# A change to a kernel

A Trainium2 kernel in raw Bass. Each change is traced through the code before it is run; then its result is given, and at the end why.

## The kernel

This version passes the check below. Parts that the changes do not touch are left out, as marked.

~~~python
from contextlib import ExitStack
import concourse.bass as bass
from concourse import mybir
F32 = mybir.dt.float32
F32R = mybir.dt.float32r
ALU = mybir.AluOpType
ACT = mybir.ActivationFunctionType
AX = mybir.AxisListType
P = 128
EPS = 1e-5
ROWS = [6, 6, 6, 6, 6, 5, 5] * 2
EXTRA = 7
THIRD = 40
CPX = 800
class Slot:
    def __init__(self, k, tiles, lag, nt):
        self.k = k
        self.a = k < nt
        self.turn = 1 <= k <= nt
        self.c = lag <= k < nt + lag
        self.c_next = lag <= k + 1 < nt + lag
        self.load_next = k + 1 < nt
# ... lines 23 to 25 left out
        self.kc = k - lag
        self.pc = self.kc % 2
        self.kn = self.kc + 1
# ... lines 29 to 31 left out
        self.next_is_first = self.c_next and self.kn % tiles == 0
        self.nb = self.b - 1
        self.phase = self.t if self.b >= 1 and self.t <= lag - tiles and self.nb < nt // tiles else None
def haar_block(nc, x, fusion_w, fusion_b, bn1_g, bn1_b, bn1_m, bn1_v, sa_w, ca_w1, ca_w2,
               proj_w, proj_b, bn2_g, bn2_b, bn2_m, bn2_v, out):
    B, C, H, W = x.shape
    H2, W2 = H // 2, W // 2
    CT = C // P
    TILES = len(ROWS)
    LAG = TILES + EXTRA
    NT = B * TILES
    RMAX = max(ROWS)
    PXM = RMAX * W2
    XPM = 4 * PXM
    NPX = H2 * W2
    RINGPX = 3 * THIRD * W2
    NCH = NPX // CPX
    HID = ca_w1.shape[0]
    OC = proj_w.shape[0]
    NB = OC // P
    KS = sa_w.shape[2]
    PAD = KS // 2
    NK = 2 * KS
    GROUP = 32
    RING = 4
    FIRST = [sum(ROWS[:t]) for t in range(TILES)]
# ... lines 58 to 61 left out
    map_dram = nc.dram_tensor("map_scratch", [2, NPX], F32, kind="Internal").ap()
    sig_dram = nc.dram_tensor("sig_scratch", [1, NPX], F32, kind="Internal").ap()
    def px_of(k):
        return ROWS[k % TILES] * W2
    def ring_px(b, px, n):
        half, rest = divmod(px, THIRD * W2)
        at = (2 * b + half) % 3 * THIRD * W2 + rest
        return slice(at, at + n)
    def ring(k):
        b, t = divmod(k, TILES)
        return ring_px(b, FIRST[t] * W2, px_of(k))
    def dram(v, k, i):
        b, t = divmod(k, TILES)
        return v[b, i, :, 4 * FIRST[t] * W2:4 * (FIRST[t] + ROWS[t]) * W2]
    with ExitStack() as ctx:
        def sb(name, shape, dt=F32):
            return ctx.enter_context(nc.sbuf_tensor(name, shape, dt))
        def sem(name):
            return ctx.enter_context(nc.semaphore(name))
        fused = sb("fused", [P, CT, RINGPX])
# ... lines 82 to 84 left out
        xre = sb("xre", [P, RING, XPM])
        wf_hi = sb("wf_hi", [P, CT, 4, C], F32R)
        wf_lo = sb("wf_lo", [P, CT, 4, C], F32R)
        wp_hi = sb("wp_hi", [P, CT, OC], F32R)
        wp_lo = sb("wp_lo", [P, CT, OC], F32R)
        y_hi = sb("y_hi", [P, 2, CT, PXM], F32R)
        y_lo = sb("y_lo", [P, 2, CT, PXM], F32R)
        relu = sb("relu", [P, 2, PXM])
        sd = sb("sd", [P, 2, 2 * PXM])
        sm = sb("sm", [P, PXM])
        sigb = sb("sigb", [P, CPX])
        maps = sb("maps", [H2, 2, W2 + 2 * PAD])
        band = sb("band", [H2, NK, H2])
        sig = sb("sig", [H2, W2])
        ident = sb("ident", [P, P])
        blockmax = sb("blockmax", [P, NPX // GROUP])
        blocksum = sb("blocksum", [P, NPX // GROUP])
# ... lines 102 to 112 left out
        pool = sb("pool", [P, CT, 2])
        hid = sb("hid", [HID, 2])
        hid_sum = sb("hid_sum", [HID, 1])
        ch = sb("ch", [P, CT])
        across_all = sigb[0:NPX // GROUP // 2, 0:4 * GROUP].rearrange("p (m h j) -> p m h j", m=2, h=2)
        gates = [sigb[:, :], xre[:, RING - 1, 0:CPX]]
        mx = sd[:, 0, 0:PXM]
        turned = sd[:, 1, 0:PXM]
        turned_sum = sd[:, 0, PXM:2 * PXM]
        turned_last = sigb[:, 4 * GROUP:4 * GROUP + PXM]
        eye_pad = relu[0:W2, 0, 0:W2 + 2 * PAD]
        taps = relu[0:W2, 1, 0:NK * KS]
        cell = xin
        y_last = sd[:, 1, 0:PXM]
        last_gate = [v[:, :, :].rearrange("p a b -> p (a b)").bitcast(F32)[:, 0:NPX // 2] for v in (x_lo, x_hi)]
        stage = fused[:, 1, 2 * THIRD * W2:3 * THIRD * W2]
        stage2 = fused[:, 0, 2 * THIRD * W2:3 * THIRD * W2]
        fw = stage[:, 0:CT * 4 * C].rearrange("p (t q c) -> p t q c", t=CT, q=4)
        fh = xre[:, :, :].rearrange("p a b -> p (a b)")[:, 0:CT * 4 * C].rearrange("p (t q c) -> p t q c", t=CT, q=4)
        pw = stage2[:, 0:NB * C].rearrange("p (t c) -> p t c", t=NB)
# ... lines 133 to 137 left out
        pp = [ctx.enter_context(nc.psum_tensor(f"pp{j}", [P, 512], F32)) for j in range(4)]
        pfs = ctx.enter_context(nc.psum_tensor("pfs", [P, 1024], F32))
        pf = [pfs[:, j * 512:(j + 1) * 512] for j in range(2)]
        pm = ctx.enter_context(nc.psum_tensor("pm", [P, 1024], F32))
# ... lines 142 to 176 left out
        xhi_ready = [sem(f"xhi_ready{i}") for i in range(CT)]
        xlo_ready = [sem(f"xlo_ready{i}") for i in range(CT)]
        x_used0 = sem("x_used0")
        f_psum = sem("f_psum")
        f_ready = sem("f_ready")
        mx_ready = sem("mx_ready")
        turned_ready = sem("turned_ready")
        blockmax_ready = sem("blockmax_ready")
        sm_ready = sem("sm_ready")
        sum_turned = sem("sum_turned")
        blocksum_ready = sem("blocksum_ready")
        across_psum = sem("across_psum")
        across_ready = sem("across_ready")
        map_stored = sem("map_stored")
        map_landed = sem("map_landed")
        conv_psum = sem("conv_psum")
# ... lines 193 to 203 left out
        hi_ready = sem("hi_ready")
        lo_ready = sem("lo_ready")
        y_ready = sem("y_ready")
        lo_pool = sem("lo_pool")
        p_psum = sem("p_psum")
        r_ready = sem("r_ready")
        sd_ready = sem("sd_ready")
        cell_ready = sem("cell_ready")
# ... lines 212 to 215 left out
        LL, LH, HL, HH = range(4)
        GATED = {2: (0, 1), 3: (2, 3), 4: (4, 5), 5: (6, 7)}
        LAST = LAG - TILES
        def other(k):
            return 3 <= k < LAG and k % 2 == 1
        def before(k):
            return max((j for j in range(max(k - 3, 0), k) if other(j) == other(k)), default=-1)
        def bank(k, o):
            return (pp if other(k) else pf)[o]
        def need(eng, s, value):
            if value > 0:
                eng.wait_ge(s, value)
        slots = [Slot(k, TILES, LAG, NT) for k in range(NT + LAG)]
        def pairs(i, k):
            return xin[:, i, 0:4 * px_of(k)].rearrange("p (z w s) -> p s z w", w=W2, s=2)
        def halves(v, i, k):
            return v[:, i, 0:4 * px_of(k)].rearrange("p (s z w) -> p s z w", s=2, w=W2)
        def adding(kc, i):
            return kc + LAG < NT or kc + LAG - NT in GATED
        def plain_upto(g):
            return sum(not adding(*divmod(n, 2)) for n in range(g + 1))
        def span_of(k):
            t = k % TILES
            block = FIRST[t] * W2 // GROUP
            return block, block * GROUP, (FIRST[t] + ROWS[t]) * W2 - block * GROUP
        THREE = 2 * (NT - LAG)
        home = [g % 3 for g in range(THREE)]
        tail_homes = [3] + home[-3:]
        home += [tail_homes[g % 4] for g in range(2 * LAG)]
        def turns(g):
            return sum(home[n] == home[g] for n in range(g))
        def uses(g, by_dma):
            return sum(home[n] == home[g] and adding(*divmod(n, 2)) == by_dma for n in range(g + 1))
        def pooled(kc):
            return kc + LAG - 1 >= NT
        def lowers(kc):
            return sum(1 if pooled(n) else CT for n in range(kc + 1))
        def wait_lower(eng, kc):
            eng.wait_ge(lo_ready, lowers(kc))
            if pooled(kc):
                eng.wait_ge(lo_pool, kc + LAG - NT)
        block = ctx.enter_context(nc.Block())
        @block.sync
        def _(sp):
            sp.dma_start(fw, fusion_w.rearrange("(t p) (q c) -> p t q c", p=P, q=4)).then_inc(w_landed, 16)
            for i, v in enumerate((fusion_b, bn1_g, bn1_b, bn1_m, bn1_v)):
                sp.dma_start(vrows[i * CT:(i + 1) * CT, :], v.rearrange("(t p) -> t p", p=P)).then_inc(v_landed, 16)
# ... lines 263 to 265 left out
            for i in range(CT):
                sp.dma_start(xin[:, i, 0:4 * px_of(0)], dram(x_v, 0, i)).then_inc(x_landed[i], 16)
            sp.dma_start(pw, proj_w.rearrange("(t p) c -> p t c", p=P)).then_inc(pw_landed, 16)
            sp.dma_start(m1, ca_w1).then_inc(mlp_landed, 16)
# ... lines 270 to 273 left out
            def load_x(k, i):
                sp.wait_ge(xlo_ready[i], k)
                sp.dma_start(xin[:, i, 0:4 * px_of(k)], dram(x_v, k, i)).then_inc(x_landed[i], 16)
            def load_residual(kc, i):
                g = 2 * kc + i
                if g == 0:
                    sp.wait_ge(wf_psum, 4)
                need(sp, stored[home[g]], 16 * turns(g))
                if g == THREE:
                    sp.wait_ge(mult_done, CT * NCH * (NT // TILES - 1))
                sp.dma_start(xre[:, home[g], 0:4 * px_of(kc)], dram(x_v, kc, i)).then_inc(xre_landed[home[g]], 16)
            def store(kc, i):
                g = 2 * kc + i
                if adding(kc, i):
                    sp.wait_ge(x_added[home[g]], 16 * uses(g, True))
                else:
                    sp.wait_ge(x_summed, plain_upto(g))
                sp.dma_start(dram(out_v, kc, i), xre[:, home[g], 0:4 * px_of(kc)]).then_inc(stored[home[g]], 16)
            def load_sig(s, c):
                if c == 0:
                    sp.wait_ge(sig_stored, 16 * (s.nb + 1))
                need(sp, mult_done, CT * (NCH * s.nb + max(c - 1, 0)))
                sp.dma_start(gates[c % 2], sig_dram[:, c * CPX:(c + 1) * CPX].to_broadcast([P, CPX])
                             ).then_inc(sigb_landed[c % 2], 16)
            def store_sig(s):
                need(sp, mult_done, CT * NCH * s.nb)
                sp.wait_ge(sig_ready, s.nb + 1)
                sp.dma_start(sig_dram.rearrange("o (h w) -> (o h) w", w=W2), sig[:, :]).then_inc(sig_stored, 16)
            def body(s):
                if s.phase in GATED and s.a:
                    if GATED[s.phase][0] == 0:
                        load_sig(s, 0)
                    load_sig(s, GATED[s.phase][1])
                if s.load_second:
                    load_x(s.k + 2, 0)
                if s.c and not s.c_is_first:
                    store(s.kc - 1, 1)
                if s.c_next and not adding(s.kn, 0):
                    load_residual(s.kn, 0)
                if s.phase in GATED and s.a and GATED[s.phase][1] + 1 < NCH:
                    load_sig(s, GATED[s.phase][1] + 1)
                if s.load_second:
                    load_x(s.k + 2, 1)
                if s.phase == 0:
                    sp.wait_ge(across_ready, 2 * (s.nb + 1))
                    for m in range(2):
                        sp.dma_start(map_dram[m:m + 1, :].rearrange("o (h p j) -> (o p) h j", h=2, j=GROUP),
                                     across_all[:, m, :, :]).then_inc(map_stored, 16)
                if s.phase == 1 and s.a:
                    store_sig(s)
                if s.c:
                    store(s.kc, 0)
                if s.c_next and not adding(s.kn, 1):
                    load_residual(s.kn, 1)
                if s.phase == 0:
                    sp.wait_ge(map_stored, 32 * (s.nb + 1))
                    need(sp, conv_psum, s.nb)
                    sp.dma_start(maps[:, :, PAD:PAD + W2], map_dram.rearrange("m (h w) -> h m w", w=W2)
                                 ).then_inc(map_landed, 16)
                if s.phase == 1 and not s.a:
                    store_sig(s)
                    for i in range(CT):
                        sp.wait_ge(xlo_ready[i], NT)
                    sp.wait_ge(f_psum, CT * NT)
                    sp.wait_ge(sig_stored, 16 * (s.nb + 1))
                    for h in range(2):
                        sp.dma_start(last_gate[h], sig_dram[:, h * NPX // 2:(h + 1) * NPX // 2].to_broadcast([P, NPX // 2])
                                     ).then_inc(last_landed[h], 16)
# ... lines 342 to 346 left out
            for p in range(RING):
                sp.wait_ge(stored[p], 16 * home.count(p))
        @block.gpsimd
        def _(gp):
            nc.gpsimd.memset(ident[:, :], 0.0).then_inc(pool_mem, 1)
            nc.gpsimd.memset(eye_pad, 0.0).then_inc(pool_mem, 1)
            nc.gpsimd.memset(maps[:, :, :], 0.0).then_inc(ones_ready, 1)
            gp.wait_ge(pool_mem, 2)
            nc.gpsimd.affine_select(out=ident[:, :], in_=ident[:, :], compare_op=ALU.not_equal, fill=1.0,
                                    base=0, pattern=[[-1, P]], channel_multiplier=1).then_inc(ident_ready, 1)
            nc.gpsimd.affine_select(out=eye_pad, in_=eye_pad, compare_op=ALU.not_equal, fill=1.0,
                                    base=PAD, pattern=[[-1, W2 + 2 * PAD]], channel_multiplier=1
                                    ).then_inc(ident_ready, 1)
            def channel_sum(s):
                k = s.k - 1
                block, px, n = span_of(k)
                here = ring_px(k // TILES, px, n)
                gp.wait_ge(f_ready, CT * (k + 1))
                if s.load_next:
                    gp.wait_ge(xlo_ready[0], s.k + 2)
                need(gp, sum_turned, k)
                nc.gpsimd.tensor_tensor(sm[:, 0:n], fused[:, 0, here], fused[:, 1, here],
                                        ALU.add).then_inc(sm_ready, 1)
            def add_x(kc, i):
                g = 2 * kc + i
                gp.wait_ge(cell_ready, 2 * (g + 1))
                nc.gpsimd.dma_start(xre[:, home[g], 0:4 * px_of(kc)], dram(x_v, kc, i), accum_op=ALU.add
                                    ).then_inc(x_added[home[g]], 16)
            def lower(kc):
                n_px = px_of(kc)
                gp.wait_ge(y_ready, kc + LAG - NT)
                gp.wait_ge(hi_ready, CT * (kc + 1))
                nc.gpsimd.tensor_tensor(y_lo[:, kc % 2, 1, 0:n_px], y_last[:, 0:n_px],
                                        y_hi[:, kc % 2, 1, 0:n_px].bitcast(F32), ALU.subtract).then_inc(lo_pool, 1)
            def sum_x(kc, i):
                g = 2 * kc + i
                gp.wait_ge(xre_landed[home[g]], 16 * uses(g, False))
                gp.wait_ge(cell_ready, 2 * (g + 1))
                for n in range(4):
                    part_of = slice(n * px_of(kc), (n + 1) * px_of(kc))
                    x = xre[:, home[g], part_of]
                    ins = nc.gpsimd.tensor_tensor(x, x, cell[:, g % 2, part_of], ALU.add)
                ins.then_inc(x_summed, 1)
            def body(s):
                if s.phase == LAST and pooled(s.kc):
                    lower(s.kc)
                if s.c and not s.c_is_first:
                    if adding(s.kc - 1, 1):
                        add_x(s.kc - 1, 1)
                    else:
                        sum_x(s.kc - 1, 1)
                if s.turn:
                    channel_sum(s)
                if s.c_next and not s.next_is_first and pooled(s.kn) and not s.a:
                    lower(s.kn)
                if s.c and adding(s.kc, 0):
                    add_x(s.kc, 0)
                elif s.c:
                    sum_x(s.kc, 0)
            for s in slots:
                body(s)
            sum_x(NT - 1, 1)
        @block.tensor
        def _(pe):
            pe.wait_ge(ident_ready, 1)
            pe.wait_ge(v_landed, 160)
# ... lines 413 to 450 left out
            def excite_channels(s):
                pe.wait_ge(hid_ready, s.nb + 1)
                need(pe, ch_ready, s.nb)
                for i in range(CT):
                    mm = pe.matmul(excited[:, i:i + 1], excite[:, i * P:(i + 1) * P], hid_sum[:, :],
                                   start=True, stop=True)
                mm.then_inc(logit_psum, 1)
# ... lines 458 to 481 left out
            def convolve(s):
                pe.wait_ge(map_landed, 16 * (s.nb + 1))
                pe.wait_ge(band_pass, KS * NK)
                for j in range(NK):
                    mm = pe.matmul(conv, band[:, j, :], maps[:, j // KS, j % KS:j % KS + W2],
                                   start=(j == 0), stop=(j == NK - 1))
                mm.then_inc(conv_psum, 1)
            def body(s):
                if s.a:
                    fusion(s, 0)
                if s.phase == LAST and not s.a:
                    excite_channels(s)
                if s.c_is_first:
                    pe.wait_ge(f_ready, CT * (LAG - 1))
                if s.c and s.phase != LAST:
                    wait_lower(pe, s.kc)
                    project(s, 0)
                if s.a:
                    fusion(s, 1)
                if s.phase == 0:
                    pe.wait_ge(mlp_ready, 2)
                    pe.wait_ge(blockmax_ready, s.k)
                    pe.wait_ge(blocksum_ready, s.k)
                    for to, blocks in ((across_sum, blocksum), (across, blockmax)):
                        for h in range(2):
                            n = NPX // GROUP // 2
                            mm = pe.transpose(to[:, h * P:(h + 1) * P], blocks[:, h * n:(h + 1) * n], ident[:, :])
                    mm.then_inc(across_psum, 1)
                if s.phase == 1 and s.a:
                    convolve(s)
                if s.phase == LAST:
                    wait_lower(pe, s.kc)
                    project(s, 0)
                if s.c:
                    project(s, 1)
                if s.phase == 1 and not s.a:
                    convolve(s)
                if s.phase == LAST - 1:
                    pe.wait_ge(pool_ready, 2 * (s.nb + 1))
                    for i in range(CT):
                        mm = pe.matmul(squeezed, squeeze[:, i, :], pool[:, i, :], start=(i == 0), stop=(i == CT - 1))
                    mm.then_inc(hid_psum, 1)
# ... lines 524 to 528 left out
        def _(act):
            def x_upper(k, i):
                act.wait_ge(x_landed[i], 16 * (k + 1))
                need(act, *((x_used0, k) if i == 0 else (f_psum, CT * k)))
                nc.scalar.activation(halves(x_hi, i, k), pairs(i, k), ACT.Copy).then_inc(xhi_ready[i], 1)
            act.wait_ge(var_ready, 2)
            nc.scalar.activation(t1[:, 1, :], t1[:, 0, :], ACT.Sqrt).then_inc(root_ready, 1)
            x_upper(0, 0)
            for o in range(CT):
                act.wait_ge(scale_ready, 1)
                act.wait_ge(fh_ready, 4 * (o + 1))
                nc.scalar.activation(fh[:, o, :, :], fh[:, o, :, :], ACT.Copy, scale=t1[:, 2, o:o + 1]
                                     ).then_inc(fhs_ready, 1)
            for q in range(4):
                act.wait_ge(wf_psum, q + 1)
                nc.scalar.activation(wf_hi[:, :, q, :], pp[q][:, :].rearrange("p (i o) -> p i o", i=CT),
                                     ACT.Copy).then_inc(wfhi_ready, 1)
            x_upper(0, 1)
            def prepare_late():
                act.wait_ge(bias_ready, 3)
                for q in range(4):
                    act.wait_ge(wp_psum, q + 1)
                    nc.scalar.activation(wp_hi[:, q // 2, (q % 2) * 512:(q % 2 + 1) * 512], pp[q][:, :],
                                         ACT.Copy).then_inc(wphi_ready, 1)
                act.wait_ge(mlp_psum, 1)
                nc.scalar.activation(squeeze[:, :, :].rearrange("p a b -> p (a b)"), pm[:, 512:512 + CT * HID],
                                     ACT.Copy).then_inc(mlp_ready, 1)
                nc.scalar.activation(excite[:, :], pm[0:HID, 640:640 + C], ACT.Copy).then_inc(mlp_ready, 1)
            def relus(s, i):
                g = 2 * s.kc + i
                n_px = px_of(s.kc)
                for n, j in enumerate((LH, HH)):
                    act.wait_ge(p_psum, 4 * g + 1 + 2 * n)
                    need(act, sd_ready, 4 * g - 2 + 2 * n)
                    nc.scalar.activation(relu[:, n, 0:n_px], pp[j][:, 0:n_px], ACT.Relu,
                                         bias=bias2[:, j * CT + i:j * CT + i + 1]).then_inc(r_ready, 1)
            def chunk_means(s, hand):
                c = GATED[s.phase - 1][hand]
                act.wait_ge(mult_done, CT * (NCH * s.nb + c + 1))
                act.wait_ge(across_ready, 2 * (s.nb + 1))
                need(act, pool_ready, 2 * s.nb)
                for i in range(CT):
# ... lines 571 to 574 left out
            def spatial_gate(s):
                act.wait_ge(conv_psum, s.nb + 1)
                need(act, sig_stored, 16 * s.nb)
                nc.scalar.activation(sig[:, :], conv, ACT.Sigmoid).then_inc(sig_ready, 1)
            def upper(kc):
                n_px = px_of(kc)
                need(act, p_psum, 8 * (kc - 1))
                if pooled(kc):
                    need(act, lo_pool, kc + LAG - NT - 1)
                    act.wait_ge(sd_ready, 8 * (NT - LAG))
                    act.wait_ge(cell_ready, 4 * (NT - LAG))
                    act.wait_ge(blockmax_ready, NT)
                    nc.scalar.activation(y_last[:, 0:n_px], fused[:, 1, ring(kc)], ACT.Copy,
                                         scale=ch[:, 1:2]).then_inc(y_ready, 1)
                for i in range(CT):
                    nc.scalar.activation(y_hi[:, kc % 2, i, 0:n_px], fused[:, i, ring(kc)], ACT.Copy,
                                         scale=ch[:, i:i + 1]).then_inc(hi_ready, 1)
            def body(s):
                if s.phase == LAST:
                    act.wait_ge(hid_psum, s.nb + 1)
                    nc.scalar.activation(hid[:, :], squeezed, ACT.Relu, accum_out=hid_sum[:, :]).then_inc(hid_ready, 1)
                if s.phase == LAST:
                    act.wait_ge(logit_psum, s.nb + 1)
                    if s.c and not s.c_is_first:
                        wait_lower(act, s.kc - 1)
                    nc.scalar.activation(ch[:, :], excited, ACT.Sigmoid).then_inc(ch_ready, 1)
                    act.wait_ge(ch_ready, s.nb + 1)
                    upper(s.kc)
                means_due = s.phase is not None and s.phase - 1 in GATED
                if means_due:
                    chunk_means(s, 0)
                if s.load_next:
                    x_upper(s.k + 1, 0)
                if s.c and s.phase != LAST:
                    relus(s, 0)
                if s.c_next and not s.next_is_first and s.phase != LAST:
                    upper(s.kn)
                if means_due:
                    chunk_means(s, 1)
                if s.load_next and other(s.k) != other(s.k + 1):
                    x_upper(s.k + 1, 1)
                if s.a:
                    if s.phase == LAST:
                        wait_lower(act, s.kc)
                    for o in range(CT):
                        act.wait_ge(f_psum, CT * s.k + o + 1)
                        nc.scalar.activation(fused[:, o, ring(s.k)], bank(s.k, o)[:, 0:px_of(s.k)], ACT.Relu,
                                             bias=bias1[:, o:o + 1]).then_inc(f_ready, 1)
                if s.load_next and other(s.k) == other(s.k + 1):
                    x_upper(s.k + 1, 1)
                if s.phase == 1 and s.a:
                    spatial_gate(s)
                if s.phase == LAST:
                    relus(s, 0)
                    upper(s.kn)
                if s.c:
                    relus(s, 1)
                if s.phase == 1 and not s.a:
                    spatial_gate(s)
# ... lines 634 to 638 left out
        def _(dve):
            steps = [0]
            def link(ins):
                steps[0] += 1
                ins.then_inc(dve_step, 1)
                dve.wait_ge(dve_step, steps[0])
# ... lines 645 to 656 left out
            def scale_and_bias(v, cols):
                link(nc.vector.tensor_tensor(t1[:, 2, cols], t1[:, 2, cols], v[:, 1, :], ALU.mult))
                link(nc.vector.tensor_tensor(t1[:, 3, cols], v[:, 0, :], v[:, 3, :], ALU.subtract))
                link(nc.vector.tensor_tensor(t1[:, 3, cols], t1[:, 3, cols], t1[:, 2, cols], ALU.mult))
                link(nc.vector.tensor_tensor(t1[:, 3, cols], t1[:, 3, cols], v[:, 2, :], ALU.add))
                ins = nc.vector.tensor_scalar(t1[:, 2, cols], t1[:, 2, cols], 0.5, None, ALU.mult)
                ins.then_inc(scale_ready, 1)
            def x_lower(k, i):
                dve.wait_ge(xhi_ready[i], k + 1)
                nc.vector.tensor_tensor(halves(x_lo, i, k), pairs(i, k), halves(x_hi, i, k).bitcast(F32),
                                        ALU.subtract).then_inc(xlo_ready[i], 1)
            dve.wait_ge(w_landed, 16)
            haar(0)
            dve.wait_ge(v_psum, 1)
            nc.vector.tensor_scalar(vectors[:, :], pm[:, 0:5 * (CT + NB)], 0.0, None, ALU.add).then_inc(v_ready, 1)
            dve.wait_ge(v_ready, 1)
            nc.vector.tensor_scalar(t1[:, 0, 0:CT], v1[:, 4, :], EPS, None, ALU.add).then_inc(var_ready, 1)
            nc.vector.tensor_scalar(t1[:, 0, CT:], v2[:, 4, :], EPS, None, ALU.add).then_inc(var_ready, 1)
            dve.wait_ge(var_ready, 2)
            dve.wait_ge(root_ready, 1)
# ... lines 677 to 684 left out
            for q in range(4):
                dve.wait_ge(wfhi_ready, q + 1)
                nc.vector.tensor_tensor(wf_lo[:, :, q, :], pp[q][:, :].rearrange("p (i o) -> p i o", i=CT),
                                        wf_hi[:, :, q, :].bitcast(F32), ALU.subtract).then_inc(wflo_ready, 1)
            def prepare_late():
                for q in range(4):
                    dve.wait_ge(wphi_ready, q + 1)
                    cols = slice((q % 2) * 512, (q % 2 + 1) * 512)
                    nc.vector.tensor_tensor(wp_lo[:, q // 2, cols], pp[q][:, :], wp_hi[:, q // 2, cols].bitcast(F32),
                                            ALU.subtract).then_inc(wplo_ready, 1)
            x_lower(0, 1)
            scale_and_bias(v2, slice(CT, CT + NB))
# ... lines 697 to 701 left out
            link(nc.vector.tensor_scalar(bias2, bias2, 0.5, None, ALU.mult))
            nc.vector.tensor_scalar(nbias2[:, :], bias2, -1.0, None, ALU.mult).then_inc(bias_ready, 1)
            ll, hl = bias2[:, LL * CT:LL * CT + CT], bias2[:, HL * CT:HL * CT + CT]
            nc.vector.tensor_tensor(both[:, 0, :], ll, hl, ALU.add).then_inc(bias_ready, 1)
            nc.vector.tensor_tensor(both[:, 1, :], ll, hl, ALU.subtract).then_inc(bias_ready, 1)
            dve.wait_ge(bias_ready, 3)
            def bands(dy):
                for j in range(NK):
                    at = (j // KS * KS + dy) * KS + j % KS
                    tap = taps[:, at:at + 1]
                    eye = eye_pad[:, dy:dy + H2]
                    if dy == 0:
                        ins = nc.vector.tensor_scalar(band[:, j, :], eye, tap, None, ALU.mult)
                    else:
                        if j == 0:
                            dve.wait_ge(band_pass, NK * dy)
                        ins = nc.vector.scalar_tensor_tensor(band[:, j, :], eye, tap, band[:, j, :],
                                                             ALU.mult, ALU.add)
                    ins.then_inc(band_pass, 1)
            def butterfly(s, i, n):
                both_rows = slice(0, 2 * px_of(s.kc))
                return pfs[:, both_rows] if n == 1 and not s.a else sd[:, n, both_rows]
            def butterflies(s, i):
                g = 2 * s.kc + i
                n_px = px_of(s.kc)
                if s.a and i == 1:
                    dve.wait_ge(turned_ready, s.k + 1)
                    dve.wait_ge(blockmax_ready, s.k + 1)
                if s.turn and (i == 1 or s.phase == LAST):
                    dve.wait_ge(blocksum_ready, s.k)
                if not s.a:
                    dve.wait_ge(f_ready, CT * NT)
                for n, j in enumerate((LL, HL)):
                    dve.wait_ge(p_psum, 4 * g + 2 + 2 * n)
                    dve.wait_ge(r_ready, 2 * g + 1 + n)
                    rows = butterfly(s, i, n).rearrange("p (y e w) -> p y e w", e=2, w=W2)
                    p = pp[j][:, 0:n_px].rearrange("p (y w) -> p y w", w=W2)
                    q = relu[:, n, 0:n_px].rearrange("p (y w) -> p y w", w=W2)
                    need(dve, cell_ready, 2 * g)
                    low = nbias2[:, j * CT + i:j * CT + i + 1]
                    nc.vector.scalar_tensor_tensor(rows[:, :, 0, :], p, low, q, ALU.max, ALU.add
                                                   ).then_inc(sd_ready, 1)
                    nc.vector.scalar_tensor_tensor(rows[:, :, 1, :], p, low, q, ALU.max, ALU.subtract
                                                   ).then_inc(sd_ready, 1)
            def cells(s, i):
                g = 2 * s.kc + i
                n_px = px_of(s.kc)
                dve.wait_ge(sd_ready, 4 * (g + 1))
                if adding(s.kc, i):
                    need(dve, stored[home[g]], 16 * turns(g))
                    to = xre[:, home[g], 0:4 * n_px]
                else:
                    dve.wait_ge(xlo_ready[CT - 1], NT)
                    need(dve, x_summed, plain_upto(g - 2))
                    to = cell[:, g % 2, 0:4 * n_px]
                px = to.rearrange("p (y w c) -> p y w c", w=W2, c=2)
                s0, s1 = (butterfly(s, i, n).rearrange("p (y w) -> p y w", w=W2) for n in range(2))
                for c, op in enumerate((ALU.add, ALU.subtract)):
                    nc.vector.scalar_tensor_tensor(px[:, :, :, c], s0, both[:, c, i:i + 1], s1, ALU.add, op
                                                   ).then_inc(cell_ready, 1)
            def gate(s, c):
                if s.a:
                    dve.wait_ge(sigb_landed[c % 2], 16 * (NCH // 2 * s.nb + c // 2 + 1))
                    g = gates[c % 2]
                else:
                    h, at = divmod(c, NCH // 2)
                    dve.wait_ge(last_landed[h], 16)
                    g = last_gate[h][:, at * CPX:(at + 1) * CPX]
                if c == 0:
                    need(dve, pool_ready, 2 * s.nb)
                for i in range(CT):
                    f = fused[:, i, ring_px(s.nb, c * CPX, CPX)]
                    nc.vector.tensor_tensor_reduce(f, f, g, 1.0, 0.0, ALU.mult, ALU.max,
                                                   part[:, 1, i, c:c + 1]).then_inc(mult_done, 1)
            def lower(kc):
                n_px = px_of(kc)
                for i in range(1 if pooled(kc) else CT):
                    dve.wait_ge(hi_ready, CT * kc + i + 1)
                    nc.vector.scalar_tensor_tensor(y_lo[:, kc % 2, i, 0:n_px], fused[:, i, ring(kc)],
                                                   ch[:, i:i + 1], y_hi[:, kc % 2, i, 0:n_px].bitcast(F32),
                                                   ALU.mult, ALU.subtract).then_inc(lo_ready, 1)
            def channel_max(s):
                block, px, n = span_of(s.k)
                here = ring_px(s.b, px, n)
                dve.wait_ge(f_ready, CT * (s.k + 1))
                if s.c:
                    dve.wait_ge(cell_ready, 4 * s.kc + 2)
                nc.vector.tensor_tensor(mx[:, 0:n], fused[:, 0, here], fused[:, 1, here], ALU.max
                                        ).then_inc(mx_ready, 1)
            def turn(s):
                block, px, n = span_of(s.k)
                blocks = -(-n // GROUP)
                dve.wait_ge(mx_ready, s.k + 1)
                need(dve, blockmax_ready, s.k)
                nc.vector.transpose(turned[:, 0:blocks * GROUP], mx[:, 0:blocks * GROUP]).then_inc(turned_ready, 1)
                dve.wait_ge(turned_ready, s.k + 1)
                need(dve, across_psum, s.b)
                nc.vector.tensor_reduce(blockmax[:, block:block + blocks],
                                        turned[:, 0:blocks * GROUP].rearrange("p (n c) -> p n c", c=GROUP),
                                        AX.X, ALU.max).then_inc(blockmax_ready, 1)
            def turn_sums(s):
                block, px, n = span_of(s.k - 1)
                blocks = -(-n // GROUP)
                dve.wait_ge(sm_ready, s.k)
                if s.phase == 0:
                    to = turned_last
                    need(dve, mult_done, CT * NCH * s.nb)
                else:
                    to = turned_sum
                    if s.c:
                        need(dve, cell_ready, 4 * s.kc if s.phase == LAST else 4 * s.kc + 2)
                need(dve, blocksum_ready, s.k - 1)
                nc.vector.transpose(to[:, 0:blocks * GROUP], sm[:, 0:blocks * GROUP]).then_inc(sum_turned, 1)
                dve.wait_ge(sum_turned, s.k)
                need(dve, across_psum, (s.k - 1) // TILES)
                nc.vector.tensor_reduce(blocksum[:, block:block + blocks],
                                        to[:, 0:blocks * GROUP].rearrange("p (n c) -> p n c", c=GROUP),
                                        AX.X, ALU.add).then_inc(blocksum_ready, 1)
            def spatial_maps(s):
                dve.wait_ge(across_psum, s.nb + 1)
                need(dve, mult_done, CT * NCH * s.nb)
                for m, (groups, op) in enumerate(((across_sum, ALU.add), (across, ALU.max))):
                    nc.vector.tensor_reduce(across_all[:, m, :, :],
                                            groups.rearrange("p (h a j) -> p h j a", h=2, j=GROUP),
                                            AX.X, op).then_inc(across_ready, 1)
            def pool_chunks(s):
                dve.wait_ge(csum_done, CT * NCH * (s.nb + 1))
                dve.wait_ge(mult_done, CT * NCH * (s.nb + 1))
                nc.vector.tensor_reduce(pool[:, :, 0], part[:, 0, :, :], AX.X, ALU.add).then_inc(pool_ready, 1)
                nc.vector.tensor_reduce(pool[:, :, 1], part[:, 1, :, :], AX.X, ALU.max).then_inc(pool_ready, 1)
            def body(s):
                ahead = s.phase == LAST
                if s.load_next:
                    x_lower(s.k + 1, 0)
                if ahead and not s.a:
                    lower(s.kc)
                elif s.c and not ahead:
                    butterflies(s, 0)
                    if s.phase == 0:
                        turn_sums(s)
                    if s.phase == LAST - 1:
                        pool_chunks(s)
                    cells(s, 0)
                if s.c_next and not s.next_is_first and not ahead:
                    lower(s.kn)
                if s.phase == LAST - 1 and not s.c:
                    pool_chunks(s)
                if s.turn and not (s.phase == 0 and s.c):
                    turn_sums(s)
                if s.phase in GATED:
                    gate(s, GATED[s.phase][0])
                if ahead:
                    butterflies(s, 0)
                    cells(s, 0)
                    if s.c_next:
                        lower(s.kn)
                if s.load_next and other(s.k) != other(s.k + 1):
                    x_lower(s.k + 1, 1)
                if s.a:
                    channel_max(s)
                if s.load_next and other(s.k) == other(s.k + 1):
                    x_lower(s.k + 1, 1)
                if s.a:
                    turn(s)
                if s.phase == 0:
                    spatial_maps(s)
                if s.c_next and s.next_is_first and s.load_next:
                    lower(s.kn)
                if s.c:
                    butterflies(s, 1)
                    cells(s, 1)
                if 1 <= s.k <= KS:
                    bands(s.k - 1)
                if s.phase in GATED:
                    gate(s, GATED[s.phase][1])
            dve.wait_ge(taps_landed, 16)
            nc.vector.tensor_scalar(taps[:, 0:KS * KS], taps[:, 0:KS * KS], 1.0 / C, None, ALU.mult
                                    ).then_inc(taps_ready, 1)
            dve.wait_ge(taps_ready, 1)
# ... lines 881 to 885 left out
_INS = ["x"] + ["L0_conv_" + n for n in (
    "fusion_w", "fusion_b", "bn1_g", "bn1_b", "bn1_m", "bn1_v", "sa_w", "ca_w1", "ca_w2",
    "proj_w", "proj_b", "bn2_g", "bn2_b", "bn2_m", "bn2_v")]
def kernel(**inputs):
# ... lines 890 to 895 left out
    for name in _INS:
        a = _np.ascontiguousarray(inputs[name])
        arrays[f"in_{name}_dram"] = a
        args.append(nc.dram_tensor(f"in_{name}_dram", a.shape, _mybir.dt.from_np(a.dtype), kind="ExternalInput").ap())
    shape = inputs["x"].shape
    args.append(nc.dram_tensor("out_0_dram", shape, _mybir.dt.float32, kind="ExternalOutput").ap())
# ... lines 902 to 905 left out
~~~

## The check

Each version is built for the chip and then run in the instruction-level simulator with its race detector on. The run must end, and the outputs must be finite and agree with the reference within bounds. A version can fail by a data race, a semaphore race, a deadlock, NaN or inf, wrong values, a read of memory that it has not written, or a refusal by the build. The simulator fills memory that was never written with NaN and refuses most reads of bytes that still belong to an earlier tile.

## Change 1, to the kernel above

~~~diff
--- before.py
+++ after.py
@@ -91,7 +91,7 @@
         y_lo = sb("y_lo", [P, 2, CT, PXM], F32R)
         relu = sb("relu", [P, 2, PXM])
         sd = sb("sd", [P, 2, 2 * PXM])
-        sm = sb("sm", [P, PXM])
+        y_full = sb("y_full", [P, PXM])
         sigb = sb("sigb", [P, CPX])
         maps = sb("maps", [H2, 2, W2 + 2 * PAD])
         band = sb("band", [H2, NK, H2])
@@ -116,14 +116,12 @@
         ch = sb("ch", [P, CT])
         across_all = sigb[0:NPX // GROUP // 2, 0:4 * GROUP].rearrange("p (m h j) -> p m h j", m=2, h=2)
         gates = [sigb[:, :], xre[:, RING - 1, 0:CPX]]
-        mx = sd[:, 0, 0:PXM]
-        turned = sd[:, 1, 0:PXM]
-        turned_sum = sd[:, 0, PXM:2 * PXM]
-        turned_last = sigb[:, 4 * GROUP:4 * GROUP + PXM]
+        stats = xre[:, RING - 1, 2 * PXM:4 * PXM]
+        turned = sd[:, 0, :]
+        turned_last = xre[:, RING - 1, 0:2 * PXM]
         eye_pad = relu[0:W2, 0, 0:W2 + 2 * PAD]
         taps = relu[0:W2, 1, 0:NK * KS]
         cell = xin
-        y_last = sd[:, 1, 0:PXM]
         last_gate = [v[:, :, :].rearrange("p a b -> p (a b)").bitcast(F32)[:, 0:NPX // 2] for v in (x_lo, x_hi)]
         stage = fused[:, 1, 2 * THIRD * W2:3 * THIRD * W2]
         stage2 = fused[:, 0, 2 * THIRD * W2:3 * THIRD * W2]
@@ -180,10 +178,9 @@
         f_psum = sem("f_psum")
         f_ready = sem("f_ready")
         mx_ready = sem("mx_ready")
-        turned_ready = sem("turned_ready")
+        sm_ready = sem("sm_ready")
+        stats_turned = sem("stats_turned")
         blockmax_ready = sem("blockmax_ready")
-        sm_ready = sem("sm_ready")
-        sum_turned = sem("sum_turned")
         blocksum_ready = sem("blocksum_ready")
         across_psum = sem("across_psum")
         across_ready = sem("across_ready")
@@ -231,7 +228,7 @@
         def halves(v, i, k):
             return v[:, i, 0:4 * px_of(k)].rearrange("p (s z w) -> p s z w", s=2, w=W2)
         def adding(kc, i):
-            return kc + LAG < NT or kc + LAG - NT in GATED
+            return kc + LAG < NT or 2 <= kc + LAG - NT < LAST
         def plain_upto(g):
             return sum(not adding(*divmod(n, 2)) for n in range(g + 1))
         def span_of(k):
@@ -240,20 +237,15 @@
             return block, block * GROUP, (FIRST[t] + ROWS[t]) * W2 - block * GROUP
         THREE = 2 * (NT - LAG)
         home = [g % 3 for g in range(THREE)]
-        tail_homes = [3] + home[-3:]
+        tail_homes = home[-3:] + [3]
         home += [tail_homes[g % 4] for g in range(2 * LAG)]
         def turns(g):
             return sum(home[n] == home[g] for n in range(g))
         def uses(g, by_dma):
             return sum(home[n] == home[g] and adding(*divmod(n, 2)) == by_dma for n in range(g + 1))
-        def pooled(kc):
-            return kc + LAG - 1 >= NT
-        def lowers(kc):
-            return sum(1 if pooled(n) else CT for n in range(kc + 1))
         def wait_lower(eng, kc):
-            eng.wait_ge(lo_ready, lowers(kc))
-            if pooled(kc):
-                eng.wait_ge(lo_pool, kc + LAG - NT)
+            eng.wait_ge(lo_ready, kc + 1)
+            eng.wait_ge(lo_pool, kc + 1)
         block = ctx.enter_context(nc.Block())
         @block.sync
         def _(sp):
@@ -279,7 +271,9 @@
                 if g == 0:
                     sp.wait_ge(wf_psum, 4)
                 need(sp, stored[home[g]], 16 * turns(g))
-                if g == THREE:
+                if g == THREE + 3:
+                    sp.wait_ge(blocksum_ready, NT)
+                    sp.wait_ge(blockmax_ready, NT)
                     sp.wait_ge(mult_done, CT * NCH * (NT // TILES - 1))
                 sp.dma_start(xre[:, home[g], 0:4 * px_of(kc)], dram(x_v, kc, i)).then_inc(xre_landed[home[g]], 16)
             def store(kc, i):
@@ -364,9 +358,9 @@
                 gp.wait_ge(f_ready, CT * (k + 1))
                 if s.load_next:
                     gp.wait_ge(xlo_ready[0], s.k + 2)
-                need(gp, sum_turned, k)
-                nc.gpsimd.tensor_tensor(sm[:, 0:n], fused[:, 0, here], fused[:, 1, here],
-                                        ALU.add).then_inc(sm_ready, 1)
+                need(gp, stats_turned, k)
+                nc.gpsimd.tensor_tensor(stats[:, 0:n], fused[:, 0, here], fused[:, 1, here], ALU.add
+                                        ).then_inc(sm_ready, 1)
             def add_x(kc, i):
                 g = 2 * kc + i
                 gp.wait_ge(cell_ready, 2 * (g + 1))
@@ -374,9 +368,9 @@
                                     ).then_inc(x_added[home[g]], 16)
             def lower(kc):
                 n_px = px_of(kc)
-                gp.wait_ge(y_ready, kc + LAG - NT)
+                gp.wait_ge(y_ready, kc + 1)
                 gp.wait_ge(hi_ready, CT * (kc + 1))
-                nc.gpsimd.tensor_tensor(y_lo[:, kc % 2, 1, 0:n_px], y_last[:, 0:n_px],
+                nc.gpsimd.tensor_tensor(y_lo[:, kc % 2, 1, 0:n_px], y_full[:, 0:n_px],
                                         y_hi[:, kc % 2, 1, 0:n_px].bitcast(F32), ALU.subtract).then_inc(lo_pool, 1)
             def sum_x(kc, i):
                 g = 2 * kc + i
@@ -388,7 +382,7 @@
                     ins = nc.gpsimd.tensor_tensor(x, x, cell[:, g % 2, part_of], ALU.add)
                 ins.then_inc(x_summed, 1)
             def body(s):
-                if s.phase == LAST and pooled(s.kc):
+                if s.phase == LAST:
                     lower(s.kc)
                 if s.c and not s.c_is_first:
                     if adding(s.kc - 1, 1):
@@ -397,12 +391,16 @@
                         sum_x(s.kc - 1, 1)
                 if s.turn:
                     channel_sum(s)
-                if s.c_next and not s.next_is_first and pooled(s.kn) and not s.a:
+                if s.c_next and not s.next_is_first and not s.a:
                     lower(s.kn)
                 if s.c and adding(s.kc, 0):
                     add_x(s.kc, 0)
                 elif s.c:
                     sum_x(s.kc, 0)
+                if s.c_next and not s.next_is_first and s.a:
+                    if s.load_next:
+                        gp.wait_ge(xlo_ready[1], s.k + 2)
+                    lower(s.kn)
             for s in slots:
                 body(s)
             sum_x(NT - 1, 1)
@@ -579,13 +577,9 @@
             def upper(kc):
                 n_px = px_of(kc)
                 need(act, p_psum, 8 * (kc - 1))
-                if pooled(kc):
-                    need(act, lo_pool, kc + LAG - NT - 1)
-                    act.wait_ge(sd_ready, 8 * (NT - LAG))
-                    act.wait_ge(cell_ready, 4 * (NT - LAG))
-                    act.wait_ge(blockmax_ready, NT)
-                    nc.scalar.activation(y_last[:, 0:n_px], fused[:, 1, ring(kc)], ACT.Copy,
-                                         scale=ch[:, 1:2]).then_inc(y_ready, 1)
+                need(act, lo_pool, kc)
+                nc.scalar.activation(y_full[:, 0:n_px], fused[:, 1, ring(kc)], ACT.Copy,
+                                     scale=ch[:, 1:2]).then_inc(y_ready, 1)
                 for i in range(CT):
                     nc.scalar.activation(y_hi[:, kc % 2, i, 0:n_px], fused[:, i, ring(kc)], ACT.Copy,
                                          scale=ch[:, i:i + 1]).then_inc(hi_ready, 1)
@@ -705,10 +699,11 @@
             nc.vector.tensor_tensor(both[:, 0, :], ll, hl, ALU.add).then_inc(bias_ready, 1)
             nc.vector.tensor_tensor(both[:, 1, :], ll, hl, ALU.subtract).then_inc(bias_ready, 1)
             dve.wait_ge(bias_ready, 3)
-            def bands(dy):
-                for j in range(NK):
-                    at = (j // KS * KS + dy) * KS + j % KS
-                    tap = taps[:, at:at + 1]
+            def bands(s):
+                due = [2 if px_of(k) < PXM else 10 for k in range(TILES)]
+                for at in range(sum(due[1:s.k]), min(sum(due[1:s.k + 1]), KS * NK)) if s.k < TILES else ():
+                    dy, j = divmod(at, NK)
+                    tap = taps[:, (j // KS * KS + dy) * KS + j % KS:][:, 0:1]
                     eye = eye_pad[:, dy:dy + H2]
                     if dy == 0:
                         ins = nc.vector.tensor_scalar(band[:, j, :], eye, tap, None, ALU.mult)
@@ -724,11 +719,9 @@
             def butterflies(s, i):
                 g = 2 * s.kc + i
                 n_px = px_of(s.kc)
-                if s.a and i == 1:
-                    dve.wait_ge(turned_ready, s.k + 1)
-                    dve.wait_ge(blockmax_ready, s.k + 1)
-                if s.turn and (i == 1 or s.phase == LAST):
+                if s.turn and i == 1:
                     dve.wait_ge(blocksum_ready, s.k)
+                    dve.wait_ge(blockmax_ready, s.k)
                 if not s.a:
                     dve.wait_ge(f_ready, CT * NT)
                 for n, j in enumerate((LL, HL)):
@@ -775,48 +768,39 @@
                                                    part[:, 1, i, c:c + 1]).then_inc(mult_done, 1)
             def lower(kc):
                 n_px = px_of(kc)
-                for i in range(1 if pooled(kc) else CT):
-                    dve.wait_ge(hi_ready, CT * kc + i + 1)
-                    nc.vector.scalar_tensor_tensor(y_lo[:, kc % 2, i, 0:n_px], fused[:, i, ring(kc)],
-                                                   ch[:, i:i + 1], y_hi[:, kc % 2, i, 0:n_px].bitcast(F32),
-                                                   ALU.mult, ALU.subtract).then_inc(lo_ready, 1)
-            def channel_max(s):
-                block, px, n = span_of(s.k)
-                here = ring_px(s.b, px, n)
-                dve.wait_ge(f_ready, CT * (s.k + 1))
-                if s.c:
-                    dve.wait_ge(cell_ready, 4 * s.kc + 2)
-                nc.vector.tensor_tensor(mx[:, 0:n], fused[:, 0, here], fused[:, 1, here], ALU.max
+                dve.wait_ge(hi_ready, CT * kc + 1)
+                nc.vector.scalar_tensor_tensor(y_lo[:, kc % 2, 0, 0:n_px], fused[:, 0, ring(kc)], ch[:, 0:1],
+                                               y_hi[:, kc % 2, 0, 0:n_px].bitcast(F32),
+                                               ALU.mult, ALU.subtract).then_inc(lo_ready, 1)
+            def turn(s):
+                block, px, n = span_of(s.k - 1)
+                here = ring_px((s.k - 1) // TILES, px, n)
+                blocks = -(-n // GROUP)
+                dve.wait_ge(f_ready, CT * s.k)
+                need(dve, stats_turned, s.k - 1)
+                nc.vector.tensor_tensor(stats[:, PXM:PXM + n], fused[:, 0, here], fused[:, 1, here], ALU.max
                                         ).then_inc(mx_ready, 1)
-            def turn(s):
-                block, px, n = span_of(s.k)
-                blocks = -(-n // GROUP)
-                dve.wait_ge(mx_ready, s.k + 1)
-                need(dve, blockmax_ready, s.k)
-                nc.vector.transpose(turned[:, 0:blocks * GROUP], mx[:, 0:blocks * GROUP]).then_inc(turned_ready, 1)
-                dve.wait_ge(turned_ready, s.k + 1)
-                need(dve, across_psum, s.b)
-                nc.vector.tensor_reduce(blockmax[:, block:block + blocks],
-                                        turned[:, 0:blocks * GROUP].rearrange("p (n c) -> p n c", c=GROUP),
-                                        AX.X, ALU.max).then_inc(blockmax_ready, 1)
-            def turn_sums(s):
-                block, px, n = span_of(s.k - 1)
-                blocks = -(-n // GROUP)
                 dve.wait_ge(sm_ready, s.k)
+                dve.wait_ge(mx_ready, s.k)
                 if s.phase == 0:
                     to = turned_last
                     need(dve, mult_done, CT * NCH * s.nb)
                 else:
-                    to = turned_sum
+                    to = turned
                     if s.c:
-                        need(dve, cell_ready, 4 * s.kc if s.phase == LAST else 4 * s.kc + 2)
+                        dve.wait_ge(cell_ready, 4 * s.kc + 2)
                 need(dve, blocksum_ready, s.k - 1)
-                nc.vector.transpose(to[:, 0:blocks * GROUP], sm[:, 0:blocks * GROUP]).then_inc(sum_turned, 1)
-                dve.wait_ge(sum_turned, s.k)
+                need(dve, blockmax_ready, s.k - 1)
+                both_maps = slice(0, PXM + blocks * GROUP)
+                nc.vector.transpose(to[:, both_maps], stats[:, both_maps]).then_inc(stats_turned, 1)
+                dve.wait_ge(stats_turned, s.k)
                 need(dve, across_psum, (s.k - 1) // TILES)
-                nc.vector.tensor_reduce(blocksum[:, block:block + blocks],
-                                        to[:, 0:blocks * GROUP].rearrange("p (n c) -> p n c", c=GROUP),
-                                        AX.X, ALU.add).then_inc(blocksum_ready, 1)
+                for m, (result, op, ready) in enumerate(((blocksum, ALU.add, blocksum_ready),
+                                                         (blockmax, ALU.max, blockmax_ready))):
+                    nc.vector.tensor_reduce(result[:, block:block + blocks],
+                                            to[:, m * PXM:m * PXM + blocks * GROUP].rearrange("p (n c) -> p n c",
+                                                                                              c=GROUP),
+                                            AX.X, op).then_inc(ready, 1)
             def spatial_maps(s):
                 dve.wait_ge(across_psum, s.nb + 1)
                 need(dve, mult_done, CT * NCH * s.nb)
@@ -833,36 +817,27 @@
                 ahead = s.phase == LAST
                 if s.load_next:
                     x_lower(s.k + 1, 0)
+                if s.load_next and other(s.k) != other(s.k + 1):
+                    x_lower(s.k + 1, 1)
                 if ahead and not s.a:
                     lower(s.kc)
-                elif s.c and not ahead:
+                if s.c:
                     butterflies(s, 0)
                     if s.phase == 0:
-                        turn_sums(s)
+                        turn(s)
                     if s.phase == LAST - 1:
                         pool_chunks(s)
                     cells(s, 0)
-                if s.c_next and not s.next_is_first and not ahead:
+                if s.c_next and not s.next_is_first:
                     lower(s.kn)
                 if s.phase == LAST - 1 and not s.c:
                     pool_chunks(s)
                 if s.turn and not (s.phase == 0 and s.c):
-                    turn_sums(s)
+                    turn(s)
                 if s.phase in GATED:
                     gate(s, GATED[s.phase][0])
-                if ahead:
-                    butterflies(s, 0)
-                    cells(s, 0)
-                    if s.c_next:
-                        lower(s.kn)
-                if s.load_next and other(s.k) != other(s.k + 1):
-                    x_lower(s.k + 1, 1)
-                if s.a:
-                    channel_max(s)
                 if s.load_next and other(s.k) == other(s.k + 1):
                     x_lower(s.k + 1, 1)
-                if s.a:
-                    turn(s)
                 if s.phase == 0:
                     spatial_maps(s)
                 if s.c_next and s.next_is_first and s.load_next:
@@ -870,8 +845,7 @@
                 if s.c:
                     butterflies(s, 1)
                     cells(s, 1)
-                if 1 <= s.k <= KS:
-                    bands(s.k - 1)
+                bands(s)
                 if s.phase in GATED:
                     gate(s, GATED[s.phase][1])
             dve.wait_ge(taps_landed, 16)
~~~

### Trace

1. The diff, in order.
- `sm` becomes `y_full`, same shape.
- `stats` = xre slot 3, cols 960:1920. `turned` = sd[:,0,0:960]. `turned_last` = xre slot 3, cols 0:960. `y_last`, `mx` and `turned_sum` go.
- Semaphores: `stats_turned` replaces `turned_ready` and `sum_turned`.
- `adding` covers tail offsets 2..6. `tail_homes` puts home 3 last. `pooled` and `lowers` go; `wait_lower` wants kc+1 on both counts.
- `load_residual` guards g == THREE+3.
- GpSimd: `channel_sum` writes stats; `lower` runs for every kc.
- ACT: `upper` fills `y_full` for every kc.
- DVE: `bands` spread out, `butterflies` waits changed, `lower` for i=0 only, `turn` merged and one slot late, body reordered (butterflies and cells first in LAST, x_lower(k+1,1) early where `other` differs).

2. Numbers. ROWS sums to 80, and with W2 = 80, NPX = 6400, PXM = 480, XPM = 1920, NCH = 8, TILES = 14, LAG = 21, LAST = 7. LAST slots have k = 7 mod 14, k >= 21, so kc is always a first tile there. First `c` slot is 21.

3. Are transposed stats columns all written? Tile 0 has n = 480, so slot 1 writes 0:480 (GpSimd) and 480:960 (DVE). Later, t=5 has n = 400, 13 blocks; columns 400:416 and the gap up to 480 hold finite earlier values. Block 87 is rewritten by t=6, whose span starts at 2784. Halves at 480 = 15*32 keep 32-column blocks aligned. The gap result is not reduced. Legal and initialised.

4. Can stats be overwritten early? `need(gp, stats_turned, k)` with k = s.k-1, and `need(dve, stats_turned, s.k - 1)`, hold both writers until the previous transpose ended. The transpose waits `sm_ready` and `mx_ready` at s.k. Closed.

5. xre slot 3 against the gates. gates[1] is cols 0:800, disjoint from stats. turned_last overlaps it: phase 0 has `need(dve, mult_done, CT * NCH * s.nb)`, so old gate reads are over. The next odd load follows sig_stored, which follows conv, maps, across_ready, across_psum and the PE's waits on blocksum_ready and blockmax_ready s.k. The setup's fh takes flat columns 0:2048, slots 0 and 1 only.

6. xre slot 3 against the tail. First tail use is g = THREE+3, offset 1, i=1, not adding, so it goes through load_residual, issued in SP slot NT. It waits for blocksum_ready NT, blockmax_ready NT and mult_done of B-1 batches: stats, turned_last and gates[1] are finished. Can that wait hang? DVE reaches turn in slot NT after butterflies(s,0), which needs nothing SP issues later. No cycle.

7. Other homes. g = THREE reuses the home of THREE-3, which is (NT-23,1); SP stores it in slot NT-1 before this load. THREE+1 follows store(NT-22,0), THREE+2 follows store(NT-22,1) in slot NT. Offset 6 (index 12, 13) is now written by cells after stored of index 8, 9. Offset 7 loads wait for index 10, 11. x_summed before offset 7 is 4, matching plain_upto(g-2) from offsets 0 and 1.

8. `turned` over sd[:,0]. In a normal c slot turn comes after cells(s,0), with `wait_ge(cell_ready, 4 * s.kc + 2)`; butterflies(s,1) waits for blocksum_ready and blockmax_ready s.k. In phase 0 it uses turned_last, between butterflies(s,0) and cells(s,0), so sd survives.

9. Does slot 21 race? Its butterflies(s,0) writes sd[:,0] with no direct wait on slot 20's reductions, since the LAST clause was removed. It waits p_psum 2; PE project(0,0) follows wait_lower(0), lo_ready 1. DVE lower(0) in slot 20 is queued behind both reductions. The Trainium skill gives VectorE a strict FIFO queue, but also warns that same-engine dependent accesses need a semaphore. Here there is one: the completion of a later DVE instruction, returned through PE. The starting kernel has the same kind of link, where blocksum_ready 21 stands for the earlier blockmax reduction over sd[:,1]. Ordered, the thinnest link so far.

10. y_full. ACT overwrites it after `need(act, lo_pool, kc)`, so GpSimd lowers 0..kc-1 have read it. GpSimd waits y_ready kc+1 and hi_ready 2(kc+1). y_hi and y_lo halves are free through p_psum 8(kc-1), which GpSimd inherits through hi_ready. The removed sd_ready and cell_ready waits guarded y_last in sd, now gone.

11. Is each kc lowered once on GpSimd? First tiles in the LAST slot; others in the slot before, either before the adds when not s.a or after when s.a. DVE likewise: first tiles in slot k-1 when load_next, otherwise in LAST. Both counts reach kc+1.

12. Deadlock in LAST with s.a. DVE sits in slot k-1 at lower(kc), needing ACT upper(kc) of slot k. ACT needs lo_pool kc from GpSimd slot k-2, and pool_ready, issued before. ACT's slot k-1 relus(.,1) needs sd_ready of butterflies(.,0), done. In slot k, DVE butterflies(s,0) needs project(kc,0) (GpSimd lower(kc) is first in its body) and relus(s,0), after fused and x_upper(k+1,1), neither needing DVE's later work. lower(kn) needs upper(kn): lo_pool kc+1 and p_psum 8kc are met. Then turn needs sm_ready; GpSimd channel_sum comes before its add_x(kc,0). No cycle.

13. GpSimd's wait on xlo_ready[1] s.k+2: DVE x_lower(k+1,1) in the same slot waits for nothing from that GpSimd lower. `other` differs only in slots 2..19, before any c; x_lower(k+1,1) at the top needs ACT after chunk_means, whose multiplications were in the previous slot. Closed.

14. Fused ring: tile k overwrites tile k-21 = kc. DVE lower(kc) and ACT upper(kc) precede; ACT's fused write follows relus' p_psum, or wait_lower in LAST. The later channel max reads ungated data: tile 13 is turned at phase 0, gates start at phase 2. blockmax writes of the next batch wait for across_psum (s.k-1)//TILES.

15. bands, taking KS = 7 (NK = 14): due sums over k = 1..13 are 10*4+2+2+10*5+2+2 = 98 = KS*NK, matching convolve's wait. Each dy > 0 waits at j == 0 for 14*dy, so a split row is still covered. taps and eye_pad in relu are last read in slot 13; relus starts in slot 21. Top tap index is 97, inside 98.

16. chunk_means, fusion and project are partly left out and not guessed at. y_full replaces sm byte for byte, so space does not move.

17. No fault stands. The riskiest new accesses are the statistics in xre slot 3, closed by the waits at `g == THREE + 3`, and slot 21's sd write, closed through lo_ready and p_psum. The forecast is a pass, with leftover risk in that indirect ordering.

Verdict before the run: it passes the check (chance of passing: 83 in 100).

### Result

The version passed the check.

## Why change 1 passed

A near version deadlocked:

~~~text
DeadlockException: Deadlock detected!
simulate(): machine quiescent with 43 timeline(s) still parked — deadlock:
  core 0 I-1297: parked on SemWait { wait: SyncWait { sync_type: semaphore, id: 132, ant_name: Some("xlo_ready0"), wait_mode: sem_ge_imm, wait_value: Some(18), wait_reg: None }, receive_overhead_ns: 8 }
  core 0 I-143: parked on SemWait { wait: SyncWait { sync_type: semaphore, id: 147, ant_name: Some("sig_ready"), wait_mode: sem_ge_imm, wait_value: Some(1), wait_reg: None }, receive_overhead_ns: 0 }
[cut]
~~~

From that version to this one:

~~~diff
--- before.py
+++ after.py
@@ -701,5 +701,5 @@
             dve.wait_ge(bias_ready, 3)
             def bands(s):
-                due = [2 if px_of(k) < PXM else 9 for k in range(TILES)]
+                due = [2 if px_of(k) < PXM else 10 for k in range(TILES)]
                 for at in range(sum(due[1:s.k]), min(sum(due[1:s.k + 1]), KS * NK)) if s.k < TILES else ():
                     dy, j = divmod(at, NK)
~~~

The thin place is the new `bands`, which spreads the band writes over slots 1 to 13 and must reach exactly the count that `convolve` waits for, `pe.wait_ge(band_pass, KS * NK)`. The line that holds it is `due = [2 if px_of(k) < PXM else 10 for k in range(TILES)]`. Slots 1 to 13 have nine full tiles and four short ones, so 9 * 10 + 4 * 2 = 98, which is KS * NK for KS = 7 and NK = 14. From slot 14 the loop is empty.

The near version has 9 in place of 10: 81 + 8 = 89 increments, nine short. PE then parks in `convolve` in slot 15, and `conv_psum` never rises. ACT parks in `spatial_gate`, so `sig_ready` stays at 0. SP parks in `store_sig` on `sig_ready` 1, as the message shows. ACT never issues `x_upper(17, 0)`, so `xlo_ready[0]` stops at 17. The parked wait for 18 is likely GpSimd's `gp.wait_ge(xlo_ready[0], s.k + 2)` in slot 16, since SP is already parked. The rule comes from the code: a wait for a count that no instruction supplies never ends.

The trace in hindsight. The forecast was right. Step 15 decided it: it summed the dues to 98 and set them against the wait in `convolve`. It took KS = 7 as given, because the shape of `sa_w` is not printed. The two runs support it: 89 increments hang and 98 suffice, and 2 * 7 * 7 = 98 is the only value of 2 * KS * KS between them.

Step 17 ranked the statistics in xre slot 3 and slot 21's sd write as the riskiest. The pass found no race there in the simulator, and settles nothing about the chip for the indirect order in step 9. Step 16 leaves `chunk_means`, `fusion` and `project` unjudged; step 12 leans on their order in part.

To carry over. When a change spreads a fixed amount of counted work over loop slots, add up the increments of every slot, short tiles and the cutoff included, and compare the total with the consumer's wait value. A total below it parks the consumer and everything behind it.
